# A change to a kernel

A Trainium2 kernel in Tile. Each change is traced through the code before it is run; then its result is given, and at the end why.

## The inputs

The reference program's inputs, by name, type and shape:

~~~text
x: float32 [4, 256, 256]
ctx_2048: float32 [4, 256, 256]
L0_attn_w_qkv: float32 [256, 768]
L0_attn_w_out: float32 [256, 256]
L0_attn_decay_param: float32 [16]
L0_xattn_Wh: float32 [2, 128, 128]
L0_xattn_wg_w: float32 [256, 256]
L0_xattn_wo_w: float32 [256, 256]
L0_xattn_gn_gamma: float32 [256]
L0_xattn_gn_beta: float32 [256]
L0_ffn_gate_w: float32 [64, 256]
L0_ffn_w_gate_up: float32 [64, 352, 256]
L0_ffn_w_down: float32 [64, 256, 176]
L0_ffn_ws_gate_up: float32 [704, 256]
L0_ffn_ws_down: float32 [256, 352]
~~~

## The kernel

This version passes the check below. Parts that the changes do not touch are left out, as marked.

~~~python
from contextlib import ExitStack
import concourse.bass as bass
import concourse.tile as tile
from concourse import mybir
from concourse.masks import make_identity
from concourse._compat import with_exitstack
F32 = mybir.dt.float32
F16 = mybir.dt.float16
F32R = mybir.dt.float32r
I32 = mybir.dt.int32
AF = mybir.ActivationFunctionType
ALU = mybir.AluOpType
AX = mybir.AxisListType
PSUM = bass.MemoryType.PSUM
DRAM = bass.MemoryType.DRAM
B, T, H = 4, 256, 256
NT = B * T
NQ = NT // 128
NE, TOPK, FF = 64, 6, 176
F0 = 112
FR = FF - F0
SFF = 352
XW = H + NE
NACC = 2
KO = 4
KH = 2 * KO
NRA = 3
NWARM = 40
NRB, NR = 12, 16
PACE = 65
AH = 6
LT, LG, LD = 3, 2, 1
NL = 4
POWX, ACTA, ACTB = True, (0,1), (0,1)
ORDER = "0001a302102012123132bb1230c30dAk123B1c2ad33CssDwwxxywzzyxzywxzwxryryzrPhHRRrkRhRrXRRvhVSheeSSSHHHEEQS"
BIG = 3.0e38
@with_exitstack
def tile_decoder(ctx: ExitStack, tc: tile.TileContext, xtok, xT, ctxT, wqkv, wout, dec, wh, whT, wg, wo,
                 gb, gateT, wgu, wd0, wd1, wsgu, wsd, dn, cst, hsel, out):
    nc = tc.nc
    pers = ctx.enter_context(tc.tile_pool(name="pers", bufs=1))
    ringa = ctx.enter_context(tc.tile_pool(name="ringa", bufs=1))
    small = ctx.enter_context(tc.tile_pool(name="small", bufs=2))
    rt = ctx.enter_context(tc.tile_pool(name="rt", bufs=1))
    mm = ctx.enter_context(tc.tile_pool(name="mm", bufs=4, space=PSUM))
    tr = ctx.enter_context(tc.tile_pool(name="tr", bufs=2, space=PSUM))
    yp = ctx.enter_context(tc.tile_pool(name="yp", bufs=2, space=PSUM))
    dram = ctx.enter_context(tc.tile_pool(name="dram", bufs=1, space=DRAM))
    t1s = ExitStack()
    t1 = t1s.enter_context(tc.tile_pool(name="t1", bufs=1))
    work = t1s.enter_context(tc.tile_pool(name="work", bufs=3))
    def load(src, shape, name, pool=None, eng=None, tag=None, bufs=None):
        t = (pool or pers).tile(shape, F32, name=name, tag=tag or name, bufs=bufs)
        (eng or nc.sync).dma_start(t, src)
        return t
    nc.scalar.preload_act_table_set("natural_log_exp_and_others")
    xs = pers.tile([128, NQ, H], F32, name="xs")
    xt = pers.tile([128, 2, NT], F32, name="xt")
    wqkv_s = t1.tile([128, 2, 3 * H], F32, name="wqkv_s")
    ctxT_s = t1.tile([128, 2, NT], F32, name="ctxT_s")
    dec_s = load(dec, [128, 2], "dec_s", small, nc.scalar)
    whT_s = load(whT, [128, 2, 128], "whT_s", t1, nc.scalar)
    hsel_s = load(hsel, [128, 2, 16], "hsel_s", t1, nc.scalar)
    for k in range(2):
        nc.sync.dma_start(xt[:, k, 0:T], xT[:, k, 0:T])
        nc.sync.dma_start(wqkv_s[:, k, H:2 * H], wqkv[:, k, H:2 * H])
    for i in (0, 2):
        nc.sync.dma_start(wqkv_s[:, :, i * H:(i + 1) * H], wqkv[:, :, i * H:(i + 1) * H])
    for b in range(B):
        cs = slice(b * T, b * T + T)
        if b:
            nc.sync.dma_start(xt[:, :, cs], xT[:, :, cs])
        nc.sync.dma_start(ctxT_s[:, :, cs], ctxT[:, :, cs])
        if b == 0:
            wh_s = load(wh, [128, 2, 128], "wh_s", t1)
            wout_s = load(wout, [128, 2, H], "wout_s", t1)
        nc.sync.dma_start(xs.rearrange("p (s b) h -> p s b h", s=2)[:, :, b, :],
                          xtok.rearrange("p (s b) h -> p s b h", s=2)[:, :, b, :])
    wg_s = load(wg, [128, 2, H], "wg_s", t1)
    dn_s = load(dn, [128, 2, 384], "dn_s", t1)
    gb_s = load(gb, [128, 2, 2], "gb_s", t1)
    wo_s = load(wo, [128, 2, H], "wo_s", t1)
    gateT_s = load(gateT, [128, 2, NE], "gateT_s", rt)
    cst_s = load(cst, [128, cst.shape[1]], "cst_s", rt)
    tmp_pools = ExitStack()
    pool = {"sh": tmp_pools.enter_context(tc.tile_pool(name="sh", bufs=1, side="right"))}
    wsgu_s = [load(wsgu[:, k, :], [128, 2 * SFF], "wsgu_s", pool["sh"], tag=t) for k, t in enumerate(("xh", "xl"))]
    wsd_s = [load(wsd[:, f, :], [128, H], "wsd_s", pool["sh"], tag=t, bufs=n)
             for f, (t, n) in enumerate((("sh_t", 2), ("sh_t", 2), ("sh_h", 3)))]
    zero = rt.tile([128, XW], F32, name="zero")
    nc.gpsimd.memset(zero, 0.0)
    xtab = dram.tile([NT + 128, XW], F32, name="xtab")
    nc.sync.dma_start(xtab[NT:NT + 128, :], zero)
    accs = []
    for i in range(NACC):
        acc = dram.tile([NT + 128, H], F32, name=f"acc{i}")
        if i:
            nc.sync.dma_start(acc[0:NT, :].rearrange("(p a) h -> p a h", p=128),
                                zero[:, None, 0:H].to_broadcast([128, NT // 128, H]))
        nc.sync.dma_start(acc[NT:NT + 128, :], zero[:, 0:H])
        accs.append(acc)
    rings, place = [ringa], {}
    def expert_tiles(j):
        place[j] = n = j if j < NR else place[(j - NR) * PACE // (NE + KH - 1 - NR)]
        pool = rings[(n >= NRA) + (n >= NRA + NRB)]
        g = pool.tile([128, 2, 2 * FF], F32, name="wgu_t", tag=f"wgu{n}")
        a = pool.tile([F0, H], F32, name="wd0_t", tag=f"wda{n}")
        r = pool.tile([FR, H], F32, name="wd1_t", tag=f"wdb{n}")
        return g, a, r
    def load_expert(e, tiles):
        g, a, r = tiles
        if isinstance(e, int):
            e = bass.ds(e, 1)
        else:
            e = bass.ds(e, 1)
        nc.sync.dma_start(g, wgu[e].rearrange("o p k f -> p (o k) f"))
        nc.sync.dma_start(a, wd0[e].rearrange("o p f -> p (o f)"))
        nc.sync.dma_start(r, wd1[e].rearrange("o p f -> p (o f)"))
        return tiles
    ident = pers.tile([128, 128], F32, name="ident")
    ones_h = rt.tile([128, 128], F16, name="ones_h")
    nc.vector.memset(ones_h, 1.0)
    make_identity(nc, ident)
    AT = t1.tile([128, 2, 2, T], F32, name="AT")
    nc.gpsimd.memset(AT[:, :, 1, 0:128], 1.0)
    dcy = small.tile([128, 2], F32, name="dcy", bufs=1)
    nc.scalar.activation(dcy, dec_s, AF.Exp, scale=-1.0)
    nc.vector.tensor_scalar(dcy, dcy, 1.0, None, ALU.add)
    nc.vector.reciprocal(dcy, dcy)
    dct = t1.tile([128, 2, T], F32, name="dct")
    nc.gpsimd.memset(dct, 1.0)
    for c in range(2):
        nc.vector.tensor_scalar(dct[:, c, :], dct[:, c, :], dcy[:, c:c + 1], None, ALU.mult)
        nc.vector.memset(dct[:, c, 0:1], 0.0)
    co = [0]
    def cslice(n):
        s = cst_s[:, co[0]:co[0] + n]
        co[0] += n
        return s
    def half(src, shape, name):
        t = rt.tile(shape, F16, name=name)
        nc.gpsimd.tensor_copy(t, src)
        return t
# ... lines 144 to 154 left out
    for e in (1e-5, 1e-3):
        eps_t[e] = pers.tile([128, 1], F32, name=f"eps{len(eps_t)}")
        nc.gpsimd.memset(eps_t[e], e)
    nhalf = pers.tile([128, 8], F32, name="nhalf")
    nc.gpsimd.memset(nhalf, -0.5)
    def rsqrt(var, n, eps):
        v = small.tile([128, n], F32, name="rs_v")
        y = small.tile([128, n], F32, name="rs_y")
        t = small.tile([128, n], F32, name="rs_t")
        nc.scalar.activation(y, var, AF.Ln, bias=eps_t[eps])
        nc.scalar.activation(y, y, AF.Exp, scale=-0.5)
        nc.vector.tensor_scalar(v, var, eps, -0.5, ALU.add, ALU.mult)
        nc.vector.tensor_tensor(t, y, y, ALU.mult)
        nc.vector.tensor_tensor(t, t, v, ALU.mult)
        nc.vector.scalar_tensor_tensor(y, t, 1.5, y, ALU.add, ALU.mult)
        return y
    def rs_power(mv, eps):
        v, ng, r, nm = (small.tile([128, 2], F32, name=f"rp_{k}", bufs=4) for k in ("v", "g", "r", "n"))
        nc.vector.tensor_scalar(v, mv[:, :, 1], eps, None, ALU.add)
        nc.vector.tensor_scalar(ng, mv[:, :, 0], -1.0, None, ALU.mult)
        nc.gpsimd.tensor_tensor(r, v, nhalf[:, 0:2], ALU.pow)
        nc.gpsimd.tensor_tensor(nm, ng, r, ALU.mult)
        return r, nm
    def stats(srcs):
        mv = small.tile([128, len(srcs), 2], F32, name="ln_mv", tag="ln_mv", bufs=4)
        for i, s in enumerate(srcs):
            st = small.tile([128, 6], F32, name="ln_st", tag="ln_st", bufs=4)
            nc.vector.bn_stats(st, s)
            nc.vector.bn_aggr(mv[:, i, :], st)
        return mv
    def normalise(dsts, srcs, mv, eps, act, by=None):
        r, nm = by or (rsqrt(mv[:, :, 1], len(srcs), eps), None)
        if act and nm is None:
            nm = small.tile([128, len(srcs)], F32, name="ln_nm", tag="ln_nm")
            nc.vector.scalar_tensor_tensor(nm, mv[:, :, 0], -1.0, r, ALU.mult, ALU.mult)
        for i, (d, s) in enumerate(zip(dsts, srcs)):
            if i in act:
                nc.scalar.activation(d, s, AF.Identity, bias=nm[:, i:i + 1], scale=r[:, i:i + 1])
            else:
                nc.vector.tensor_scalar(d, s, mv[:, i, 0:1], r[:, i:i + 1], ALU.subtract, ALU.mult)
    KT = t1.tile([128, 2, NT], F32, name="KT")
    V = t1.tile([128, 2, 2, B, 128], F32, name="V")
    W = t1.tile([128, 2, B, T], F32, name="W")
    ps = tr.tile([128, 128], F32, name="ps_warm", tag="tr")
    for _ in range(NWARM):
        nc.tensor.matmul(ps, ones_h, ones_h, start=True, stop=True)
    gm2 = t1.tile([128, 2, 128], F32, name="gm2")
    ps = tr.tile([128, 2, 128], F32, name="ps_wh", tag="tr")
    for h in range(2):
        nc.tensor.matmul(ps[:, h, :], whT_s[:, h, :], whT_s[:, h, :], start=True, stop=True)
    nc.scalar.copy(gm2, ps)
    def flat(t):
        return t.rearrange("p c t -> p (c t)")
    wsgu_h = pool["sh"].tile([128, 2, 2 * SFF], F32R, name="wsgu_h")
    wsd_h = pool["sh"].tile([128, 3, H], F32R, name="wsd_h")
    wsgu_l = pool["sh"].tile([128, 2, 2 * SFF], F32R, name="wsgu_l")
    wsd_l = pool["sh"].tile([128, 3, H], F32R, name="wsd_l")
    def shared_weights():
        for ws, hi, lo in ((wsgu_s, wsgu_h, wsgu_l), (wsd_s, wsd_h, wsd_l)):
            for i, w in enumerate(ws):
                nc.scalar.copy(hi[:, i, :], w)
                nc.gpsimd.tensor_tensor(lo[:, i, :], w, hi[:, i, :], ALU.subtract)
            yield
    sps = [yp.tile([128, 384], F32, name=f"ps_s{h}", tag="yp") for h in range(2)]
    def attn(b):
        cs = slice(b * T, b * T + T)
        blk = [slice(b * T + st * 128, b * T + st * 128 + 128) for st in range(2)]
        def qkv(i):
            ps = mm.tile([128, 2, T], F32, name="ps_qkv", tag="mm")
            for c in range(2):
                for k in range(2):
                    nc.tensor.matmul(ps[:, c, :], wqkv_s[:, k, i * H + c * 128:i * H + c * 128 + 128],
                                     xt[:, k, cs], start=(k == 0), stop=(k == 1))
            return ps
        def phi(ps, i):
            f = work.tile([128, 2, T], F32, name="f_t", tag=f"f{i}")
            e = work.tile([128, 2, T], F32, name="e_t", tag="e_t")
            r = work.tile([128, 2, T], F32, name="r_t", tag="r_t")
            nc.scalar.activation(e, ps, AF.Exp)
            nc.scalar.activation(r, ps, AF.Relu)
            nc.vector.scalar_tensor_tensor(f, e, 1.0, r, ALU.min, ALU.add)
            return f
        kf = phi(qkv(1), 1)
        yield
        qf = phi(qkv(0), 0)
        ks = work.tile([128, 2, T], F32, name="ks", tag="ks")
        nc.vector.tensor_tensor_scan(flat(ks), flat(dct), flat(kf), 0.0, ALU.mult, ALU.add)
        nc.gpsimd.tensor_tensor(ks, qf, ks, ALU.mult)
        yield
        kvs = work.tile([128, 2, T], F32, name="kvs", tag="kvs")
        nc.vector.tensor_tensor(kf, kf, qkv(2), ALU.mult)
        nc.vector.tensor_tensor_scan(flat(kvs), flat(dct), flat(kf), 0.0, ALU.mult, ALU.add)
        nc.gpsimd.tensor_tensor(kvs, qf, kvs, ALU.mult)
        yield
        ps = tr.tile([128, 2, 16], F32, name="ps_den", tag="tr")
        for st in range(2):
            for c in range(2):
                nc.tensor.matmul(ps[:, st, :], ks[:, c, st * 128:st * 128 + 128], hsel_s[:, c, :],
                                 start=(c == 0), stop=(c == 1))
        rec = small.tile([128, 2, 16], F32, name="rec")
        nc.vector.tensor_scalar(rec, ps, 1e-6, None, ALU.max)
        nc.vector.reciprocal(rec, rec)
        rx = work.tile([128, 2, 2, 128], F32, name="rx")
        nc.scalar.copy(rx.rearrange("p s c (h d) -> p (s c h) d", d=16),
                       rec.rearrange("p s h -> p (s h)")[:, :, None].to_broadcast([128, 32, 16]))
        yield
        ps = tr.tile([128, 2, T], F32, name="ps_rec", tag="tr")
        for c in range(2):
            for st in range(2):
                nc.tensor.transpose(ps[:, c, st * 128:st * 128 + 128], rx[:, st, c, :], ident)
        nc.vector.tensor_tensor(kvs, kvs, ps, ALU.mult)
        yield
        xb = [xs[:, st * 4 + b, :] for st in range(2)]
        ps = mm.tile([128, 2, H], F32, name="ps_o", tag="mm")
        for st in range(2):
            for c in range(2):
                nc.tensor.matmul(ps[:, st, :], kvs[:, c, st * 128:st * 128 + 128], wout_s[:, c, :],
                                 start=(c == 0), stop=(c == 1))
            nc.vector.tensor_tensor(xb[st], ps[:, st, :], xb[st], ALU.add)
        normalise(xb, xb, stats(xb), 1e-5, (0,))
        yield
        ps = tr.tile([128, 2, T], F32, name="ps_x1t", tag="tr")
        for k in range(2):
            for st in range(2):
                nc.tensor.transpose(ps[:, k, st * 128:st * 128 + 128], xb[st][:, k * 128:(k + 1) * 128], ident)
        nc.scalar.copy(xt[:, :, cs], ps)
        yield
        for h in range(2):
            for tt in range(2):
                o, s0 = (0, 0) if tt == 0 else (256, 128)
                nc.tensor.matmul(sps[h][:, o:o + T - s0], KT[:, h, blk[tt]], xt[:, h, b * T + s0:b * T + T],
                                 start=(b == 0 and tt == 0), stop=(b == B - 1 and tt == 1))
        yield
    def keys(b):
        cs = slice(b * T, b * T + T)
        ps = mm.tile([128, 2, T], F32, name="ps_k", tag="mm")
        for h in range(2):
            nc.tensor.matmul(ps[:, h, :], gm2[:, h, :], ctxT_s[:, h, cs], start=True, stop=True)
        nc.scalar.copy(KT[:, :, cs], ps)
        yield
        ps = mm.tile([128, 2, 2, 128], F32, name="ps_v", tag="mm")
        for tt in range(2):
            for h in range(2):
                nc.tensor.matmul(ps[:, tt, h, :], ctxT_s[:, h, slice(b * T + tt * 128, b * T + tt * 128 + 128)], wh_s[:, h, :], start=True, stop=True)
        nc.scalar.copy(V[:, :, :, b, :], ps)
        yield
    def gates(b):
        cs = slice(b * T, b * T + T)
        ps = mm.tile([128, 2, T], F32, name="ps_w", tag="mm")
        for m in range(2):
            for k in range(2):
                nc.tensor.matmul(ps[:, m, :], wg_s[:, k, m * 128:(m + 1) * 128], xt[:, k, cs],
                                 start=(k == 0), stop=(k == 1))
        nc.scalar.activation(W[:, :, b, :], ps, AF.Relu)
        yield
    def run(gens, order):
        for c in order:
            next(gens[c], None)
    M_h = pers.tile([128, NQ, NE], F16, name="M_h")
    wtab = pers.tile([128, NQ, NE], F32, name="wtab")
    hots = []
    def weights_of_keys():
        for h in range(2):
            ab = work.tile([128, 512], F32, name="ab", tag="ks")
            nc.scalar.activation(ab[:, 0:384], sps[h], AF.Abs)
            for tt in range(2):
                o, s0 = (0, 0) if tt == 0 else (256, 128)
                n = T - s0
                nc.vector.tensor_tensor(AT[:, h, tt, s0:T], ab[:, o:o + n], dn_s[:, h, o:o + n], ALU.mult)
                nc.vector.tensor_scalar(AT[:, h, tt, s0:T], AT[:, h, tt, s0:T], 1.0, None, ALU.max)
            yield
    def xattn(st, i):
        q0 = st * 4 + 2 * i
        ps = mm.tile([128, 2, H], F32, name="ps_ov", tag="mm")
        for h in range(2):
            for tt in range(2):
                nc.tensor.matmul(ps.rearrange("p b (h e) -> p b h e", h=2)[:, :, h, :],
                                 AT[:, h, tt, st * 128:st * 128 + 128], V[:, tt, h, 2 * i:2 * i + 2, :],
                                 start=(tt == 0), stop=(tt == 1))
        yield
        ob = [ps[:, b, :] for b in range(2)]
        n_t = work.tile([128, 2, H], F32, name="n_t")
        mv = stats(ob)
        normalise([n_t[:, b, :] for b in range(2)], ob, mv, 1e-3, ACTA, rs_power(mv, 1e-3) if POWX else None)
        yield
        ps = tr.tile([128, 2, 2, 128], F32, name="ps_nt", tag="tr")
        for h in range(2):
            for b in range(2):
                nc.tensor.transpose(ps[:, h, b, :], n_t[:, b, h * 128:(h + 1) * 128], ident)
        y = work.tile([128, 2, 2, 128], F32, name="y_t", tag="r_t")
        for h in range(2):
            nc.scalar.activation(y[:, h], ps[:, h], AF.Identity, bias=gb_s[:, h, 1:2], scale=gb_s[:, h, 0:1])
            nc.vector.tensor_tensor(y[:, h], y[:, h], W[:, h, 2 * i:2 * i + 2, st * 128:st * 128 + 128], ALU.mult)
        yield
        xq = xs[:, q0:q0 + 2, :]
        xb = [xs[:, q0 + b, :] for b in range(2)]
        ps = yp.tile([128, 2, H], F32, name="ps_wo", tag="yp")
        for b in range(2):
            for m in range(2):
                nc.tensor.matmul(ps[:, b, :], y[:, m, b, :], wo_s[:, m, :], start=(m == 0), stop=(m == 1))
        nc.vector.tensor_tensor(xq, ps, xq, ALU.add)
        mv = stats(xb)
        normalise(xb, xb, mv, 1e-5, ACTB, rs_power(mv, 1e-5) if POWX else None)
        yield
        ps = tr.tile([128, 2, 2, 128], F32, name="ps_x2t", tag="tr")
        for k in range(2):
            for b in range(2):
                nc.tensor.transpose(ps[:, k, b, :], xb[b][:, k * 128:(k + 1) * 128], ident)
        nc.scalar.copy(xt[:, :, q0 * 128:q0 * 128 + 256].rearrange("p k (b s) -> p k b s", b=2), ps)
        yield
    ha, hb, ab, ex, zs, lgs, nmx = {}, {}, {}, {}, {}, {}, {}
    def quad(st):
        return slice(st * 4, st * 4 + 4)
    def route(st):
        qs = quad(st)
        ps = mm.tile([128, 4, NE], F32, name="ps_l", tag="mm")
        for i in range(4):
            for k in range(2):
                nc.tensor.matmul(ps[:, i, :], xt[:, k, st * 512 + i * 128:st * 512 + i * 128 + 128],
                                 gateT_s[:, k, :], start=(k == 0), stop=(k == 1))
        lgs[st] = lg = pool["sh"].tile([128, 4, NE], F32, name="lg", bufs=2)
        nc.scalar.copy(lg, ps)
        nc.scalar.dma_start(xtab[st * 512:st * 512 + 512, 0:H].rearrange("(q p) h -> p q h", p=128), xs[:, qs, :])
        yield
        t8 = small.tile([128, 4, 8], F32, name="t8")
        nmx[st] = small.tile([128, 4], F32, name="nmx")
        mr = pool["sh"].tile([128, 4, NE], F32, name="mr")
        for i in range(4):
            nc.vector.max(t8[:, i, :], lg[:, i, :])
        nc.vector.tensor_scalar(nmx[st], t8[:, :, 0], -1.0, None, ALU.mult)
        nc.vector.memset(t8[:, :, TOPK:8], BIG)
        for i in range(4):
            nc.vector.match_replace(mr[:, i, :], t8[:, i, :], lg[:, i, :], BIG)
        mh = M_h[:, qs, :]
        nc.vector.tensor_scalar(mh, mr, BIG, None, ALU.is_equal)
        yield
        pc = mm.tile([128, 4, NE], F32, name="ps_c", tag="mm")
        nc.tensor.matmul(pc, tri_h, mh, start=True, stop=False)
        for q in range(st * 4):
            nc.tensor.matmul(pc, ones_h, M_h[:, q:q + 1, :].to_broadcast([128, 4, NE]), start=False, stop=False)
        for i in range(3):
            nc.tensor.matmul(pc[:, i + 1:4, :], ones_h,
                             M_h[:, st * 4 + i:st * 4 + i + 1, :].to_broadcast([128, 3 - i, NE]),
                             start=False, stop=False)
        nc.tensor.matmul(pc, negi_h, mh, start=False, stop=True)
        z = pool["sh"].tile([128, 4, NE], F32, name="z_t")
        a_h = rt.tile([128, 4, NE], F16, name=f"a_h{st}")
        b_h = pool["sh"].tile([128, 4, NE], F16, name="b_h")
        ab[st] = a_h
        nc.vector.tensor_scalar(z, pc, 1.0 / 16.0, 64.0 - 0.46875, ALU.mult, ALU.add)
        nc.vector.tensor_scalar(a_h, z, 12582912.0, 12582912.0, ALU.add, ALU.subtract)
        nc.vector.scalar_tensor_tensor(b_h, a_h, -16.0, pc, ALU.mult, ALU.add)
        yield
        hb[st] = pool["hot"].tile([128, 4, 16, NE], F16, name=f"hotB{st}")
        for v in range(16):
            nc.vector.tensor_scalar(hb[st][:, :, v, :], b_h, float(v - NT), None, ALU.is_equal)
        yield
        ha[st] = pool["hot"].tile([128, 4, 4, 16, 16], F16, name=f"hotA{st}")
        levels(st, 0, 8)
        yield
    def levels(st, lo, hi):
        for v in range(lo, hi):
            nc.vector.scalar_tensor_tensor(ha[st].rearrange("p q g v e -> p (q g) v e")[:, :, v, :],
                                           ab[st].rearrange("p q (g e) -> p (q g) e", g=4), float(v),
                                           vtx[:, quad(st), :].rearrange("p q (g e) -> p (q g) e", g=4),
                                           ALU.is_equal, ALU.mult)
    def exps():
        for st in range(2):
            ex[st] = pool["sh"].tile([128, 4, NE], F32, name="ex", bufs=2)
            zs[st] = small.tile([128, 4], F32, name="zs")
            for i in range(4):
                nc.scalar.activation(ex[st][:, i, :], lgs[st][:, i, :], AF.Exp, bias=nmx[st][:, i:i + 1],
                                     accum_out=zs[st][:, i:i + 1])
        yield
    def gate_weights(st):
        qs = quad(st)
        sm = small.tile([128, 4], F32, name="sm")
        nc.gpsimd.tensor_tensor(ex[st], ex[st], M_h[:, qs, :], ALU.mult)
        nc.vector.tensor_reduce(sm, ex[st], AX.X, ALU.add)
        nc.vector.scalar_tensor_tensor(sm, zs[st], 1e-20, sm, ALU.mult, ALU.add)
        nc.vector.reciprocal(sm, sm)
        nc.vector.tensor_tensor(wtab[:, qs, :], ex[st], sm[:, :, None].to_broadcast([128, 4, NE]), ALU.mult)
        nc.scalar.dma_start(xtab[st * 512:st * 512 + 512, H:XW].rearrange("(q p) h -> p q h", p=128),
                            wtab[:, qs, :])
        yield
    sact = {0: [], 1: []}
    def shared_up(st):
        cs = slice(st * 512, st * 512 + 512)
        xh = pool["sh"].tile([128, 2, 512], F32R, name="xh", tag="xh")
        xl = pool["sh"].tile([128, 2, 512], F32R, name="xl", tag="xl")
        nc.scalar.copy(xh, xt[:, :, cs])
        nc.gpsimd.tensor_tensor(xl, xt[:, :, cs], xh, ALU.subtract)
        yield
        for f in range(3):
            n = 128 if f < 2 else SFF - 256
            pu = mm.tile([128, 512], F32, name="ps_su", tag="mm")
            pg = mm.tile([128, 512], F32, name="ps_sg", tag="mm")
            for p_, o in ((pg, 0), (pu, SFF)):
                for i, (w, x_) in enumerate(((wsgu_h, xh), (wsgu_l, xh), (wsgu_h, xl))):
                    for k in range(2):
                        nc.tensor.matmul(p_[0:n, :], w[:, k, o + f * 128:o + f * 128 + n], x_[:, k, :],
                                         start=(i == k == 0), stop=(i == 2 and k == 1))
            t = pool["sh"].tile([128, 512], F32, name="sh_t", tag="sh_t", bufs=2)
            th = pool["sh"].tile([128, 512], F32R, name="sh_h", tag="sh_h", bufs=3)
            tl = pool["sh"].tile([128, 512], F32R, name="sh_l", bufs=3)
            nc.scalar.activation(t[0:n], pg[0:n, :], AF.Silu)
            nc.vector.tensor_tensor(t[0:n], t[0:n], pu[0:n, :], ALU.mult)
            nc.scalar.copy(th[0:n], t[0:n])
            nc.gpsimd.tensor_tensor(tl[0:n], t[0:n], th[0:n], ALU.subtract)
            sact[st].append((th, tl, n))
            yield
    def shared_down(st):
        for i in range(2):
            ps = yp.tile([128, 2, H], F32, name="ps_sd", tag="yp")
            for q in (2 * i, 2 * i + 1):
                tok_ = slice(q * 128, q * 128 + 128)
                for f, (th, tl, n) in enumerate(sact[st]):
                    for j, (t, w) in enumerate(((th, wsd_h), (th, wsd_l), (tl, wsd_h))):
                        nc.tensor.matmul(ps[:, q % 2, :], t[0:n, tok_], w[0:n, f, :],
                                         start=(f == j == 0), stop=(f == j == 2))
            q0 = st * 4 + 2 * i
            nc.vector.tensor_tensor(xs[:, q0:q0 + 2, :], xs[:, q0:q0 + 2, :], ps, ALU.add)
            nc.scalar.dma_start(accs[0][q0 * 128:q0 * 128 + 256, :].rearrange("(q p) h -> p q h", p=128),
                                xs[:, q0:q0 + 2, :])
            yield
    idxs = pers.tile([128, NE], I32, name="idxs")
    idxo = pers.tile([128, KO], I32, name="idxo")
    def slots(lv, g):
        ps = mm.tile([128, 16, 16], F32, name="ps_g", tag="mm")
# ... lines 484 to 487 left out
        gm = pool["p2"].tile([128, 16, 16], F32, name="gm", bufs=2)
        nc.vector.tensor_tensor(gm, ps, msk1.rearrange("p (b e) -> p b e", b=16), ALU.mult)
        rb = small.tile([128, 16], F32, name="rb")
        nc.vector.tensor_reduce(rb, gm, AX.X, ALU.add)
        xx = small.tile([128, 8, 16], F16, name="xx", bufs=4)
# ... lines 493 to 495 left out
    def finish(src, dst, n):
        tmp = small.tile([128, 16], F32, name="ix_t")
        nc.vector.tensor_scalar(tmp[:, 0:n], src, 0.0, pcol, ALU.is_equal, ALU.mult)
        nc.vector.scalar_tensor_tensor(dst, src, float(NT), tmp[:, 0:n], ALU.add, ALU.add)
    gat, tok, act, ahead, ysp = {}, {}, {}, {}, []
    def gather(j):
        xg = pool["xg"].tile([128, XW], F32, name="xg")
        ix = idxs[:, j:j + 1] if j < NE else idxo[:, j - NE:j - NE + 1]
        nc.gpsimd.indirect_dma_start(out=xg, out_offset=None, in_=xtab,
                                     in_offset=bass.IndirectOffsetOnAxis(ap=ix, axis=0))
        gat[j] = xg, ix
    def tables():
        for g in range(4):
            xx = slots(0, g)
            ps = yp.tile([128, 16], F32, name="ps_ix", tag="yp")
            nc.tensor.matmul(ps, xx, sel16_h, start=True, stop=True)
            finish(ps, idxs[:, g * 16:(g + 1) * 16], 16)
            yield
        for j in range(AH):
            gather(j)
        yield
    def pools():
        t1s.close()
        pool["p2"] = ctx.enter_context(tc.tile_pool(name="p2", bufs=1, reuse_waits="tile"))
        pool["xg"] = ctx.enter_context(tc.tile_pool(name="xg", bufs=AH + 1, reuse_waits="tile"))
        pool["hot"] = ctx.enter_context(tc.tile_pool(name="hot", bufs=1, reuse_waits="tile"))
        rings.append(ctx.enter_context(tc.tile_pool(name="ringb", bufs=1, reuse_waits="tile")))
        for j in range(NRA, NRA + NRB):
            ahead[j] = load_expert(j, expert_tiles(j))
        yield
    def more_ring():
        tmp_pools.close()
        pool["mw"] = ctx.enter_context(tc.tile_pool(name="mw", bufs=3, side="right", reuse_waits="tile"))
        rings.append(ctx.enter_context(tc.tile_pool(name="ringc", bufs=1, side="right", reuse_waits="tile")))
        for j in range(NRA + NRB, NR):
            ahead[j] = load_expert(j, expert_tiles(j))
        yield
    gens = {"s": weights_of_keys(), "k": shared_weights(), "X": exps(), "S": tables(), "P": pools(), "Q": more_ring()}
    for i in range(4):
        gens["wxyz"[i]] = xattn(i // 2, i % 2)
    for b in range(B):
        gens["0123"[b]], gens["abcd"[b]], gens["ABCD"[b]] = attn(b), keys(b), gates(b)
    for st in range(2):
        gens["rR"[st]], gens["vV"[st]], gens["hH"[st]], gens["eE"[st]] = (route(st), gate_weights(st), shared_up(st),
                                                                        shared_down(st))
    for j in range(NRA):
        ahead[j] = load_expert(j, expert_tiles(j))
    run(gens, ORDER)
    p2, mw = pool["p2"], pool["mw"]
    ntile = NE + KO
    oh = pers.tile([128, KH, NE], F32, name="oh")
    eidi = pers.tile([128, KH], I32, name="eidi")
    hd = pers.tile([128, NE], F32, name="hd")
    fli = pers.tile([128, 1], I32, name="fli")
    put = []
    def beyond():
        pn = mm.tile([128, NE], F32, name="ps_n", tag="mm")
        for q in range(NQ):
            nc.tensor.matmul(pn, ones_h, M_h[:, q, :], start=(q == 0), stop=(q == NQ - 1))
        cnt = small.tile([128, NE], F32, name="cnt", bufs=1)
        nc.vector.tensor_copy(cnt, pn)
        ov = small.tile([128, 2, NE], F32, name="ov", bufs=1)
        for i in range(2):
            nc.vector.tensor_scalar(ov[:, i, :], cnt, 128.0 + 64 * i, None, ALU.is_gt)
        one64 = small.tile([128, NE], F32, name="one64", bufs=1)
        nc.vector.memset(one64, 1.0)
        yield
        nh = small.tile([128, NE], F32, name="nh", bufs=1)
        rk = small.tile([128, 2, NE], F32, name="rk", bufs=1)
        nc.vector.tensor_tensor(nh, ov[:, 0, :], ov[:, 1, :], ALU.add)
        nc.vector.tensor_tensor_scan(rk[:, 1, :], one64, nh, 0.0, ALU.mult, ALU.add)
        nc.vector.tensor_tensor(rk[:, 0, :], rk[:, 1, :], ov[:, 1, :], ALU.subtract)
        nc.vector.tensor_tensor(rk, rk, ov, ALU.mult)
        nc.vector.tensor_scalar(rk, rk, -1.0, None, ALU.add)
        yield
        oh1 = p2.tile([128, KH, NE], F32, name="oh1", tag="eid")
        for i, o in enumerate((oh, oh1)):
            nc.vector.tensor_tensor(o, rk[:, i:i + 1, :].to_broadcast([128, KH, NE]),
                                    iotaj[:, :, None].to_broadcast([128, KH, NE]), ALU.is_equal)
# ... lines 575 to 577 left out
        eid = p2.tile([128, KH, NE], F32, name="eid", tag="eid")
        nc.vector.tensor_tensor(eid, oh, iotae[:, None, :].to_broadcast([128, KH, NE]), ALU.mult)
        eidr = small.tile([128, KH], F32, name="eidr", bufs=1)
# ... lines 581 to 583 left out
        left = small.tile([128, NE], F32, name="left", bufs=1)
# ... lines 585 to 587 left out
        flr = small.tile([128, 1], F32, name="flr", bufs=1)
# ... lines 589 to 591 left out
        for st in range(2):
# ... lines 593 to 595 left out
        for g in range(4):
            xx = slots(1, g)
            tq = small.tile([128, 2, NE], F32, name="tq")
            rg = small.tile([128, 2], F32, name="rg")
            nc.vector.tensor_tensor(tq, gsel[:, None, g * NE:(g + 1) * NE].to_broadcast([128, 2, NE]), rk, ALU.mult)
            nc.vector.tensor_reduce(rg, tq, AX.X, ALU.add)
            sj = small.tile([128, 2, KH], F16, name="sj", bufs=4)
# ... lines 603 to 606 left out
        po = yp.tile([128, KO], F32, name="ps_io", tag="yp")
# ... lines 608 to 614 left out
        last = pers.tile([128, NL], F32, name="last")
        nc.vector.tensor_copy(last, idxo[:, KO - NL:KO])
        tid = pool["hot"].tile([128, NT], I32, name="tid", tag="hotB1")
        nc.gpsimd.iota(tid, pattern=[[1, NT]], base=0, channel_multiplier=0)
        for i in range(NL):
            if i % 2 == 0:
                pt = pool["hot"].tile([128, 2, NT], F32R, name="put", tag=("hotA0", "hotB0")[i // 2])
# ... lines 622 to 626 left out
    def halves(src, name, bufs, eng):
        hi, lo = (mw.tile(list(src.shape), F32R, name=name + k, tag=name + k, bufs=bufs) for k in "hl")
        if eng is nc.scalar:
            eng.copy(hi, src)
        else:
            eng.tensor_copy(hi, src)
        nc.vector.tensor_tensor(lo, src, hi, ALU.subtract)
        return hi, lo
    def weights(j):
        if j < NE:
            return [ahead.pop(j) if j in ahead else load_expert(j, expert_tiles(j))]
        ws = []
        for h in (2 * (j - NE), 2 * (j - NE) + 1):
            ev = nc.sync.value_load(eidi[0:1, h:h + 1], min_val=0, max_val=NE - 1)
            ws.append(load_expert(ev, expert_tiles(NE + h)))
        return ws
    def gate_up(ws, xk, pool=mm, tag="mm"):
        pg = pool.tile([128, 3, 128], F32, name="ps_gu", tag=tag)
        sA = mw.tile([128, 128], F32, name="sA", tag="sA", bufs=LG + 2)
        sC = mw.tile([128, 128], F32, name="sC", tag="sC", bufs=LG + 2)
# ... lines 647 to 655 left out
        return sA, sC
    def shares(ws):
        n = 128 // len(ws)
        return [(h, slice(h * n, h * n + n)) for h in range(len(ws))]
    def down_split(parts):
        py = yp.tile([128, H], F32, name="ps_y", tag="yp")
        n = len(parts)
        for i, ((sh_, sl), (wh_, wl), k) in enumerate(parts):
            nc.tensor.matmul(py, sh_[0:k], wh_[0:k], start=(i == 0), stop=False)
            nc.tensor.matmul(py, sh_[0:k], wl[0:k], start=False, stop=False)
            nc.tensor.matmul(py, sl[0:k], wh_[0:k], start=False, stop=(i == n - 1))
        return py
    def down(ws, sA, sC):
        py = yp.tile([128, H], F32, name="ps_y", tag="yp")
        for h, t in shares(ws):
            _, a, r = ws[h]
            nc.tensor.matmul(py[t, :], sC[0:FR, t], r, start=True, stop=False)
            nc.tensor.matmul(py[t, :], sA[0:F0, t], a, start=False, stop=True)
        return py
    def tokens(j, xg):
        pt = tr.tile([128, 2, 128], F32, name="ps_xt", tag="tr")
        for k in range(2):
            nc.tensor.transpose(pt[:, k, :], xg[:, k * 128:(k + 1) * 128], ident)
        xk = mw.tile([128, 2, 128], F32, name="xk", tag="xk")
        nc.scalar.copy(xk, pt)
        if j >= NE:
            wt = small.tile([128, 1], F32, name="w_o")
            tq = small.tile([128, NE], F32, name="tq2")
# ... lines 684 to 691 left out
    def place_rows(t):
        if not sums:
            sums.extend(mm.tile([128, 2, H], F32, name="ps_z", tag="mm") for _ in range(4))
        for i in range(4):
            for q in range(2):
                for k in range(2):
                    nc.tensor.matmul(sums[i][:, q, :], put[t][:, (2 * i + q) * 128:(2 * i + q) * 128 + 128],
                                     ysp[t][:, k, :], start=(t == q == k == 0), stop=(i == 0 and t == NL - 1 and q == k == 1))
    for i in range(-LT, ntile):
# ... lines 701 to 710 left out
        if i == ntile - NL:
            y1 = pool["hot"].tile([128, NQ, H], F32, name="y1", tag="hotA1")
# ... lines 713 to 729 left out
        py = down_split(act.pop(i)) if i < NE else down(*act.pop(i))
        if i + NL < ntile:
            ys = mw.tile([128, H], F32, name="ys", tag="ys", bufs=4)
# ... lines 733 to 736 left out
        else:
            if not ysp:
                ysps = pool["hot"].tile([128, NL, 2, H], F32R, name="ysp", tag="hotB1")
# ... lines 740 to 743 left out
            if len(ysp) > 1:
                place_rows(len(ysp) - 2)
    def add_sums(src, stop):
        for i in range(1, 4):
            nc.tensor.matmul(sums[i], ident, src[:, 2 * i:2 * i + 2, :], start=False, stop=stop)
    place_rows(NL - 1)
    with tc.If(more > 0):
        nc.gpsimd.memset(xs, 0.0)
        rest = p2.tile([128, NQ, NE], F32, name="rest", tag="eid")
        for st in range(2):
            pc = tr.tile([128, 4, NE], F32, name="ps_fc", tag="tr")
# ... lines 755 to 766 left out
        with tc.For_i(0, NE, 1) as ev:
            ws = [load_expert(ev, expert_tiles(0))]
            rc = small.tile([128, NQ], F32, name="rc")
# ... lines 770 to 780 left out
    def measure(i):
        mvs[i] = mv = stats(zs[i])
        rs[i] = rs_power(mv, 1e-5)
# ... lines 784 to 789 left out
_INS = ["xtok", "xT", "ctxT", "wqkv", "wout", "dec", "wh", "whT", "wg", "wo", "gb", "gateT", "wgu", "wd0", "wd1",
        "wsgu", "wsd", "dn", "cst", "hsel"]
def _layout(inputs):
# ... lines 793 to 796 left out
    def kp(w):
        return w.reshape(w.shape[0] // 128, 128, w.shape[1]).transpose(1, 0, 2)
# ... lines 799 to 824 left out
    D = np.where(expo[None] <= 0, gam[:, None, None] ** expo[None], 0.0).astype(f)
    Dn = D / np.sqrt(D.sum(-1, dtype=f))[:, None, :] / np.sqrt(f(128))
    DT = Dn.transpose(2, 0, 1)
# ... lines 828 to 841 left out
def kernel(**inputs):
# ... lines 843 to 846 left out
    for name, a in _layout(inputs).items():
        arrays[f"in_{name}_dram"] = a
        args.append(nc.dram_tensor(f"in_{name}_dram", a.shape, mybir.dt.from_np(a.dtype), kind="ExternalInput").ap())
    o = nc.dram_tensor("out_0_dram", (128, NQ, H), F32, kind="ExternalOutput").ap()
# ... lines 851 to 856 left out
~~~

## The check

Each version is built for the chip and then run in the instruction-level simulator with its race detector on. The run must end, and the outputs must be finite and agree with the reference within bounds. A version can fail by a data race, a semaphore race, a deadlock, NaN or inf, wrong values, a read of memory that it has not written, or a refusal by the build. The simulator fills memory that was never written with NaN and refuses most reads of bytes that still belong to an earlier tile. Tile gives a tile its slot at its first write; tiles of one tag take their slots in the order in which the code first writes them, while other ready work may be reordered; a deadlock over slots is found when the kernel is built.

## Change 1, to the kernel above

~~~diff
--- before.py
+++ after.py
@@ -24,13 +24,17 @@
 NACC = 2
 KO = 4
 KH = 2 * KO
-NRA = 3
+NRA = 0
 NWARM = 40
-NRB, NR = 12, 16
+NRB, NR = 13, 16
 PACE = 65
 AH = 6
 LT, LG, LD = 3, 2, 1
-NL = 4
+NL = 3
+GBE = ("a", "gpsimd")
+PLAIN = {(0, 1)}
+RESPE = True
+ADDW = (lambda nc: nc.gpsimd, lambda nc: nc.gpsimd)
 POWX, ACTA, ACTB = True, (0,1), (0,1)
 ORDER = "0001a302102012123132bb1230c30dAk123B1c2ad33CssDwwxxywzzyxzywxzwxryryzrPhHRRrkRhRrXRRvhVSheeSSSHHHEEQS"
 BIG = 3.0e38
@@ -49,8 +53,8 @@
     t1s = ExitStack()
     t1 = t1s.enter_context(tc.tile_pool(name="t1", bufs=1))
     work = t1s.enter_context(tc.tile_pool(name="work", bufs=3))
-    def load(src, shape, name, pool=None, eng=None, tag=None, bufs=None):
-        t = (pool or pers).tile(shape, F32, name=name, tag=tag or name, bufs=bufs)
+    def load(src, shape, name, pool=None, eng=None):
+        t = (pool or pers).tile(shape, F32, name=name)
         (eng or nc.sync).dma_start(t, src)
         return t
     nc.scalar.preload_act_table_set("natural_log_exp_and_others")
@@ -83,10 +87,9 @@
     gateT_s = load(gateT, [128, 2, NE], "gateT_s", rt)
     cst_s = load(cst, [128, cst.shape[1]], "cst_s", rt)
     tmp_pools = ExitStack()
-    pool = {"sh": tmp_pools.enter_context(tc.tile_pool(name="sh", bufs=1, side="right"))}
-    wsgu_s = [load(wsgu[:, k, :], [128, 2 * SFF], "wsgu_s", pool["sh"], tag=t) for k, t in enumerate(("xh", "xl"))]
-    wsd_s = [load(wsd[:, f, :], [128, H], "wsd_s", pool["sh"], tag=t, bufs=n)
-             for f, (t, n) in enumerate((("sh_t", 2), ("sh_t", 2), ("sh_h", 3)))]
+    pool = {"shw": tmp_pools.enter_context(tc.tile_pool(name="shw", bufs=1, side="right"))}
+    wsgu_s = load(wsgu, [128, 2, 2 * SFF], "wsgu_s", pool["shw"])
+    wsd_s = load(wsd, [128, 3, H], "wsd_s", pool["shw"])
     zero = rt.tile([128, XW], F32, name="zero")
     nc.gpsimd.memset(zero, 0.0)
     xtab = dram.tile([NT + 128, XW], F32, name="xtab")
@@ -194,7 +197,7 @@
                 nc.vector.tensor_scalar(d, s, mv[:, i, 0:1], r[:, i:i + 1], ALU.subtract, ALU.mult)
     KT = t1.tile([128, 2, NT], F32, name="KT")
     V = t1.tile([128, 2, 2, B, 128], F32, name="V")
-    W = t1.tile([128, 2, B, T], F32, name="W")
+    W = t1.tile([128, 2, 2, B, T], F32, name="W")
     ps = tr.tile([128, 128], F32, name="ps_warm", tag="tr")
     for _ in range(NWARM):
         nc.tensor.matmul(ps, ones_h, ones_h, start=True, stop=True)
@@ -205,26 +208,40 @@
     nc.scalar.copy(gm2, ps)
     def flat(t):
         return t.rearrange("p c t -> p (c t)")
-    wsgu_h = pool["sh"].tile([128, 2, 2 * SFF], F32R, name="wsgu_h")
-    wsd_h = pool["sh"].tile([128, 3, H], F32R, name="wsd_h")
-    wsgu_l = pool["sh"].tile([128, 2, 2 * SFF], F32R, name="wsgu_l")
-    wsd_l = pool["sh"].tile([128, 3, H], F32R, name="wsd_l")
+    wsgu_h = pool["shw"].tile([128, 2, 2 * SFF], F32R, name="wsgu_h")
+    wsd_h = pool["shw"].tile([128, 3, H], F32R, name="wsd_h")
+    wsgu_l = pool["shw"].tile([128, 2, 2 * SFF], F32R, name="wsgu_l")
+    wsd_l = pool["shw"].tile([128, 3, H], F32R, name="wsd_l")
     def shared_weights():
-        for ws, hi, lo in ((wsgu_s, wsgu_h, wsgu_l), (wsd_s, wsd_h, wsd_l)):
-            for i, w in enumerate(ws):
-                nc.scalar.copy(hi[:, i, :], w)
-                nc.gpsimd.tensor_tensor(lo[:, i, :], w, hi[:, i, :], ALU.subtract)
+        for w, hi, lo in ((wsgu_s, wsgu_h, wsgu_l), (wsd_s, wsd_h, wsd_l)):
+            nc.scalar.copy(hi, w)
+            nc.gpsimd.tensor_tensor(lo, w, hi, ALU.subtract)
             yield
     sps = [yp.tile([128, 384], F32, name=f"ps_s{h}", tag="yp") for h in range(2)]
+    wq_h = t1.tile([128, 2, 3 * H], F32R, name="wq_h")
+    wq_l = t1.tile([128, 2, 3 * H], F32R, name="wq_l")
+    xparts = {}
+    def split_x(b, eng):
+        xparts[b] = hi, lo = [work.tile([128, 2, T], F32R, name=f"x_{k}", tag=f"x_{k}", bufs=2) for k in "hl"]
+        src = xt[:, :, b * T:b * T + T]
+        nc.scalar.copy(hi, src)
+        eng.tensor_tensor(lo, src, hi, ALU.subtract)
+    def split_w(i, eng):
+        o = slice(i * H, i * H + H)
+        nc.scalar.copy(wq_h[:, :, o], wqkv_s[:, :, o])
+        eng.tensor_tensor(wq_l[:, :, o], wqkv_s[:, :, o], wq_h[:, :, o], ALU.subtract)
     def attn(b):
         cs = slice(b * T, b * T + T)
         blk = [slice(b * T + st * 128, b * T + st * 128 + 128) for st in range(2)]
         def qkv(i):
             ps = mm.tile([128, 2, T], F32, name="ps_qkv", tag="mm")
+            xh, xl = xparts.get(b, (None, None))
+            pairs = [(wqkv_s, xt[:, :, cs])] if (b, i) in PLAIN else [(wq_h, xh), (wq_l, xh), (wq_h, xl)]
             for c in range(2):
-                for k in range(2):
-                    nc.tensor.matmul(ps[:, c, :], wqkv_s[:, k, i * H + c * 128:i * H + c * 128 + 128],
-                                     xt[:, k, cs], start=(k == 0), stop=(k == 1))
+                for n, (w, x_) in enumerate(pairs):
+                    for k in range(2):
+                        nc.tensor.matmul(ps[:, c, :], w[:, k, i * H + c * 128:i * H + c * 128 + 128], x_[:, k, :],
+                                         start=(n == k == 0), stop=(n == len(pairs) - 1 and k == 1))
             return ps
         def phi(ps, i):
             f = work.tile([128, 2, T], F32, name="f_t", tag=f"f{i}")
@@ -234,7 +251,13 @@
             nc.scalar.activation(r, ps, AF.Relu)
             nc.vector.scalar_tensor_tensor(f, e, 1.0, r, ALU.min, ALU.add)
             return f
+        if b and b not in xparts:
+            split_x(b, nc.gpsimd)
         kf = phi(qkv(1), 1)
+        if b == 0:
+            split_x(0, nc.vector)
+            for i in (0, 2, 1):
+                split_w(i, nc.vector)
         yield
         qf = phi(qkv(0), 0)
         ks = work.tile([128, 2, T], F32, name="ks", tag="ks")
@@ -245,6 +268,8 @@
         nc.vector.tensor_tensor(kf, kf, qkv(2), ALU.mult)
         nc.vector.tensor_tensor_scan(flat(kvs), flat(dct), flat(kf), 0.0, ALU.mult, ALU.add)
         nc.gpsimd.tensor_tensor(kvs, qf, kvs, ALU.mult)
+        if b + 1 < B and b + 1 not in xparts:
+            split_x(b + 1, nc.gpsimd)
         yield
         ps = tr.tile([128, 2, 16], F32, name="ps_den", tag="tr")
         for st in range(2):
@@ -305,7 +330,14 @@
             for k in range(2):
                 nc.tensor.matmul(ps[:, m, :], wg_s[:, k, m * 128:(m + 1) * 128], xt[:, k, cs],
                                  start=(k == 0), stop=(k == 1))
-        nc.scalar.activation(W[:, :, b, :], ps, AF.Relu)
+        w = work.tile([128, 2, T], F32, name="w_t", tag="e_t")
+        nc.scalar.activation(w, ps, AF.Relu)
+        for m in range(2):
+            for i, eng in enumerate(GBE):
+                if eng == "a":
+                    nc.scalar.activation(W[:, i, m, b, :], w[:, m, :], AF.Copy, scale=gb_s[:, m, i:i + 1])
+                else:
+                    getattr(nc, eng).tensor_scalar(W[:, i, m, b, :], w[:, m, :], gb_s[:, m, i:i + 1], None, ALU.mult)
         yield
     def run(gens, order):
         for c in order:
@@ -343,18 +375,24 @@
                 nc.tensor.transpose(ps[:, h, b, :], n_t[:, b, h * 128:(h + 1) * 128], ident)
         y = work.tile([128, 2, 2, 128], F32, name="y_t", tag="r_t")
         for h in range(2):
-            nc.scalar.activation(y[:, h], ps[:, h], AF.Identity, bias=gb_s[:, h, 1:2], scale=gb_s[:, h, 0:1])
-            nc.vector.tensor_tensor(y[:, h], y[:, h], W[:, h, 2 * i:2 * i + 2, st * 128:st * 128 + 128], ALU.mult)
+            w0, w1 = (W[:, i_, h, 2 * i:2 * i + 2, st * 128:st * 128 + 128] for i_ in range(2))
+            nc.vector.tensor_tensor(y[:, h], ps[:, h], w0, ALU.mult)
+            ADDW[h](nc).tensor_tensor(y[:, h], y[:, h], w1, ALU.add)
         yield
         xq = xs[:, q0:q0 + 2, :]
         xb = [xs[:, q0 + b, :] for b in range(2)]
         ps = yp.tile([128, 2, H], F32, name="ps_wo", tag="yp")
+        if RESPE:
+            nc.tensor.matmul(ps, ident, xq, start=True, stop=False)
         for b in range(2):
             for m in range(2):
-                nc.tensor.matmul(ps[:, b, :], y[:, m, b, :], wo_s[:, m, :], start=(m == 0), stop=(m == 1))
-        nc.vector.tensor_tensor(xq, ps, xq, ALU.add)
-        mv = stats(xb)
-        normalise(xb, xb, mv, 1e-5, ACTB, rs_power(mv, 1e-5) if POWX else None)
+                nc.tensor.matmul(ps[:, b, :], y[:, m, b, :], wo_s[:, m, :], start=(m == 0 and not RESPE),
+                                 stop=(b == m == 1 if RESPE else m == 1))
+        zb = [ps[:, b, :] for b in range(2)] if RESPE else xb
+        if not RESPE:
+            nc.vector.tensor_tensor(xq, ps, xq, ALU.add)
+        mv = stats(zb)
+        normalise(xb, zb, mv, 1e-5, ACTB, rs_power(mv, 1e-5) if POWX else None)
         yield
         ps = tr.tile([128, 2, 2, 128], F32, name="ps_x2t", tag="tr")
         for k in range(2):
@@ -372,13 +410,13 @@
             for k in range(2):
                 nc.tensor.matmul(ps[:, i, :], xt[:, k, st * 512 + i * 128:st * 512 + i * 128 + 128],
                                  gateT_s[:, k, :], start=(k == 0), stop=(k == 1))
-        lgs[st] = lg = pool["sh"].tile([128, 4, NE], F32, name="lg", bufs=2)
+        lgs[st] = lg = pool["shw"].tile([128, 4, NE], F32, name="lg", bufs=2)
         nc.scalar.copy(lg, ps)
         nc.scalar.dma_start(xtab[st * 512:st * 512 + 512, 0:H].rearrange("(q p) h -> p q h", p=128), xs[:, qs, :])
         yield
         t8 = small.tile([128, 4, 8], F32, name="t8")
         nmx[st] = small.tile([128, 4], F32, name="nmx")
-        mr = pool["sh"].tile([128, 4, NE], F32, name="mr")
+        mr = pool["shw"].tile([128, 4, NE], F32, name="mr")
         for i in range(4):
             nc.vector.max(t8[:, i, :], lg[:, i, :])
         nc.vector.tensor_scalar(nmx[st], t8[:, :, 0], -1.0, None, ALU.mult)
@@ -397,9 +435,9 @@
                              M_h[:, st * 4 + i:st * 4 + i + 1, :].to_broadcast([128, 3 - i, NE]),
                              start=False, stop=False)
         nc.tensor.matmul(pc, negi_h, mh, start=False, stop=True)
-        z = pool["sh"].tile([128, 4, NE], F32, name="z_t")
+        z = pool["shw"].tile([128, 4, NE], F32, name="z_t")
         a_h = rt.tile([128, 4, NE], F16, name=f"a_h{st}")
-        b_h = pool["sh"].tile([128, 4, NE], F16, name="b_h")
+        b_h = pool["shw"].tile([128, 4, NE], F16, name="b_h")
         ab[st] = a_h
         nc.vector.tensor_scalar(z, pc, 1.0 / 16.0, 64.0 - 0.46875, ALU.mult, ALU.add)
         nc.vector.tensor_scalar(a_h, z, 12582912.0, 12582912.0, ALU.add, ALU.subtract)
@@ -516,6 +554,7 @@
         yield
     def pools():
         t1s.close()
+        pool["sh"] = tmp_pools.enter_context(tc.tile_pool(name="sh", bufs=1, side="right", reuse_waits="tile"))
         pool["p2"] = ctx.enter_context(tc.tile_pool(name="p2", bufs=1, reuse_waits="tile"))
         pool["xg"] = ctx.enter_context(tc.tile_pool(name="xg", bufs=AH + 1, reuse_waits="tile"))
         pool["hot"] = ctx.enter_context(tc.tile_pool(name="hot", bufs=1, reuse_waits="tile"))
~~~

### Trace

1. Hunks in order.
- Constants: `NRA` 3→0, `NRB` 12→13, `NL` 4→3; new `GBE`, `PLAIN`, `RESPE`, `ADDW`.
- `load` loses `tag` and `bufs`.
- Early right-side pool becomes "shw"; `wsgu_s` [128,2,704] and `wsd_s` [128,3,256] are whole tiles with their own tags.
- `W` doubles to [128,2,2,B,T].
- hi/lo shared weights move to "shw"; `shared_weights` copies whole tiles; new `wq_h`, `wq_l` in t1, tags `x_h`, `x_l` (bufs=2) in work; `qkv` uses three F32R pairs except (0,1).
- `attn` step 1: `split_x`, `split_w`.
- `attn` step 3: `split_x(b+1)`.
- `gates`: tile `w` (tag `e_t`), scaled writes into `W[:, i, m, b, :]`.
- `xattn`: `y` from `w0`, `w1`; residual through the PE into `ps_wo`; stats read PSUM.
- `route`: `lg`, `mr`, `z_t`, `b_h` move to "shw".
- `pools`: opens "sh" after `t1s.close()`.
Deciding lines of _layout, attn, beyond, gate_up, kernel, slots, tokens are partly left out and are not guessed at.

2. Rings. `rings[(n >= 0) + (n >= 13)]`: n=0..12 gives ringb, n=13..15 gives ringc; ringa stays empty. `pools` loads 0..12, `more_ring` 13..15; the ringa loop is empty. For j=16, `place[0]`=0; for j=40, 24*65//55=28, already placed; for j=71, 55*65//55=65, placed. `expert_tiles(0)` in the `For_i` resolves to ringb, open on `ctx`. All indices resolve.

3. Pool "sh" before use? ORDER: "…wzwxryryzrP h H RR r k R h…". The r steps before P use only "shw" and `rt`. `h` and `H` (xh, xl), `X` (ex) and `sh_t` come after P. No missing key. "sh" is opened above "shw" on the right side and both close in `more_ring` in reverse order.

4. Slots `x_h`/`x_l`, two each. ORDER starts "0001a302102012123132bb1230…".
- '0' step 1: qkv(1) plain, then `split_x(0)` writes x0.
- '0' step 2: qkv(0) reads x0.
- '0' step 3: qkv(2) is the last read of x0; `split_x(1)` writes x1 into slot 2.
- '1' step 1: x1 exists; qkv(1) reads x1.
- '3' step 1: 3 is not in `xparts`, so `split_x(3)` needs a slot; x0 is free once qkv(2) of b=0 has run. Slots hold x1 and x3.
- '0' step 4, then '2' step 1: `split_x(2)` needs a slot. x1's remaining readers are '1' steps 2 and 3, x3's are '3' steps 2 and 3, all later in the code.
Question: can b=1 finish its reads without anything behind x2?

5. What '1' steps 2 and 3 need. Tile may reorder ready work, but first writes within one tag follow code order. Tag "mm" first writes in code order:
- #1 qkv b0 i1, #2 b0 i0, #3 b0 i2
- #4 b1 i1
- #5 `ps_k` of keys a
- #6 b3 i1
- #7 b2 i1 ('2' step 1)
- #8 b1 i0 ('1' step 2)
The first write of #7 is `matmul(ps[:, 0, :], wq_h[:, 0, ...], xh[:, 0, :], start=True)` with `xh` = x_h of b=2, since (2,1) is not in `PLAIN`. It cannot run before `nc.scalar.copy(hi, src)` of `split_x(2)` has a slot.

6. The cycle, both exits tested.
- Exit through x1: its release needs the matmuls of qkv(0) for b=1, which write mm tile #8. #8 may be first written only after #7. #7 waits on x2, and x2 waits on that release.
- Exit through x3: its release needs qkv(0) and qkv(2) of b=3. '3' step 2 is at position 16 of ORDER, after '2' step 1 at position 7, so its mm tile also stands behind #7.
The same holds in work tags: `e_t` and `r_t` of `phi(qkv(1), 1)` for b=2 precede those of b=1 step 2. Free mm slots (bufs=4) do not help, because the block is order and not capacity. Three x tiles (1, 3, 2) must be live at once against `bufs=2`. The guard `if b + 1 < B and b + 1 not in xparts` at '1' step 3 finds 2 already present and changes nothing. This is a deadlock over slots on every schedule, found while the kernel is built.

7. Who writes `wq_h`/`wq_l` first? `split_w` for i in (0,2,1) runs at the end of '0' step 1, before qkv(0) of b=0 reads columns 0:256 and before b=1 reads 256:512. `wqkv_s` is fully loaded by the early DMAs. `split_x(b)` reads `xt` columns before `nc.scalar.copy(xt[:, :, cs], ps)` overwrites them at step 7 of the same b. GpSimd operands there are SBUF only.

8. `start`/`stop` in `qkv`. Per c, `start=(n == k == 0)`; c=0 completes six matmuls before c=1 starts in the same bank. The Trainium skill, PSUM — Partial Sum Buffer, says a first matmul clears written-bits of the bank but not data, so the finished c=0 half keeps its values.

9. `RESPE`. `matmul(ps, ident, xq, start=True)` writes 512 fp32 columns, one bank, setting all bits; the four following matmuls have `start=False` and add `y·wo`. `stats(zb)` on VectorE and `activation` (ACTB=(0,1)) on ScalarE read the bank; Tile serialises same-bank pairs. `rs_power` on GpSimd reads only `small` tiles and `nhalf`. The result equals the former sum.

10. Gate algebra. Before: (ps·g + β)·relu. After: ps·(relu·g) + relu·β, with i=0 scaled by `gb_s[:, m, 0:1]` and i=1 by `gb_s[:, m, 1:2]`. It matches. Writers: 'A', 'B', 'C', 'D' all precede the first 'w'. The GpSimd add touches `y` and `W`, both SBUF. Whether `AF.Copy` accepts a pointer scale: the Trainium skill, ScalarE activation tables, notes only that Copy has its own operand handling; left open.

11. Early SBUF growth per partition. Added: `W` +8 KiB, `wq_h`+`wq_l` 12 KiB, x tags 4×2 KiB = 8 KiB, `wsgu_s`+`wsd_s` 8.5 KiB; total 36.5 KiB. Removed: ringa 3×(2816+1024+1024) B ≈ 14.25 KiB; xh, xl 8 KiB, sh_t 4, sh_h 6, sh_l 6, ex 2 = 26 KiB; total about 40 KiB. The early phase shrinks slightly. After P, ringb takes one more expert (4.75 KiB), "shw" keeps 8.5 KiB extra, ringa gives back 14.25 KiB: about even. The full total cannot be formed because `cst` is unseen.

12. `NL`=3. `idxo[:, 1:4]` fills `last`; `put` tiles for i=0,1,2 use tags hotA0 and hotB0; `place_rows` starts at t=0 and stops at t=2. The printed lines use `NL` symbolically throughout.

13. Weighing. The slot cycle of steps 4–6 is certain and is met during scheduling, early in the program. An operand refusal for the Copy scale, or a space refusal, is possible but not shown by the printed lines. The forecast is a deadlock found at build, on tags `x_h`/`x_l` with `bufs=2`.

Verdict before the run: it deadlocks (chance of passing: 7 in 100).

### Result

The version deadlocked.

~~~text
DeadlockException: Deadlock detected!
Tile x_h_358 (needed by I-360, InstTensorCopy from kernel.py::227) is waiting for a slot of tag 'x_h' (without tag= or offset=, a tile's tag is its name) of pool 'work' (bufs=2); all of that tag's slots are held by x_h_298, x_h_325.
If the tiles on a line above must be live at the same time, raise bufs= for their tag or give some of them another tag.
  line 890, in kernel: with tile.TileContext(nc) as tc:
~~~

## Trying a fix

Steps 4 to 6 found this: x_h_358 is the tile of b=2, while x_h_298 and x_h_325, those of b=1 and b=3, hold both slots. Starting b=3 after `qkv(2)` of b=1 leaves two live and, unlike a third buffer, takes no SBUF.

~~~diff
--- before.py
+++ after.py
@@ -37,5 +37,5 @@
 ADDW = (lambda nc: nc.gpsimd, lambda nc: nc.gpsimd)
 POWX, ACTA, ACTB = True, (0,1), (0,1)
-ORDER = "0001a302102012123132bb1230c30dAk123B1c2ad33CssDwwxxywzzyxzywxzwxryryzrPhHRRrkRhRrXRRvhVSheeSSSHHHEEQS"
+ORDER = "0001a021020132123132bb1230c30dAk123B1c2ad33CssDwwxxywzzyxzywxzwxryryzrPhHRRrkRhRrXRRvhVSheeSSSHHHEEQS"
 BIG = 3.0e38
 @with_exitstack
~~~

The code order becomes x0, x1, x2, x3: x2 takes x0's slot, and x3 takes x1's once `qkv(2)` of b=1 has been read from it. Both releases stand earlier in the code, and `f1` still has at most three tiles live. No character is lost, so every generator takes as many steps as before. An open risk is the pointer scale of `AF.Copy`. Chance of passing: 73 in 100.

The patched version passed the check.

The pass confirms that starting b=3 later cures the fault for the check, and that no second fault stood behind it there; the patched version was not run on a chip. All of the change stays, including both slots of each tag. What goes is the early place of the first step of b=3: in code order it now stands after six steps of b=0, three of b=1 and two of b=2. Another place is `bufs=3` in `split_x`, at 4 KiB per partition.

## Why change 1 failed

By the check's stated rule, tiles of one tag are first written in code order. The remaining reads of both holders write "mm" tiles that come after the one whose first write reads the tile of b=2, so neither slot of `x_h` comes free. Before the change `qkv` read the persistent `xt`: its input held no rotating slot, and the same ORDER was safe.

The build yields no program.

On a chip. The build stops while the instructions are being ordered, so no program exists and nothing reaches a chip.

The trace in hindsight. Steps 4 to 6 decided it, with the right cause. The positions 7 and 16 hold when counted from zero.

Step 3 is false in "use only "shw" and `rt`": those steps also take `t8` and `nmx` from `small`, and `ps_l` and `ps_c` from `mm`. Its quote of ORDER also has one wrong letter: the string reads "xzwxryryzrP", not "wzwxryryzrP". No key is missing all the same.

Step 1 is false in naming `attn` among the functions that are partly left out: `attn` is printed in full. The six matmuls of step 8 are two for the plain case (0, 1), whose list `pairs` has one entry; its conclusion stands.

The doubts of steps 10 and 13 are settled for the check: the patched version keeps `GBE = ("a", "gpsimd")` and passes, so `AF.Copy` with a pointer scale is accepted, and the space suffices. It also keeps `RESPE = True` and `NL = 3`, so steps 9 and 12 are borne out in their results.

To carry over. When a change adds a rotating tag whose tiles are read across several steps of interleaved generators, walk the code order and count the tiles live at each first write against `bufs`. Where the count is larger, test whether the holders' remaining readers stand behind the waiting tile, by data or in another tag's write order. It is a deadlock if they do; a larger count alone is not one, since other ready work may be reordered.
